# Softmax denominators in attention: all probability sums moved from the Pool engine to TensorE matmuls against ones

A Trainium2 kernel in raw Bass, reviewed for correctness before it was run.

## The reference

~~~python
import numpy as np
import jax
import jax.numpy as jnp
def _softmax(x, axis=-1):
    return jax.nn.softmax(x, axis=axis)
def _gelu(x):
    return jax.nn.gelu(x, approximate=True)
def _silu(x):
    return jax.nn.silu(x)
def _sigmoid(x):
    return jax.nn.sigmoid(x)
def _layernorm(x, axis=-1, eps=1e-05):
    m = jnp.mean(x, axis=axis, keepdims=True)
    v = jnp.var(x, axis=axis, keepdims=True)
    return (x - m) / jnp.sqrt(v + eps)
def _scatter_add(tgt, idx, src, axis=0):
    return tgt.at[idx].add(src)
def _segment_sum(src, seg, n):
    return jax.ops.segment_sum(src, seg, n)
kernel_name = 'mk_cond_seq_d2_seqx_r2_2882f8'
def setup_inputs(seed: int=0):
    np.random.seed(seed)
    _w = jnp.asarray
    def _rec_inputs():
        import jax
        import jax.numpy as jnp
        _rk = jax.random.key(seed)
        x = 7.22e-05 + 1 * jax.random.normal(jax.random.fold_in(_rk, 1), (2, 2048, 512), jnp.float32)
        _lenS = 2048 - jax.random.randint(jax.random.fold_in(_rk, 7), (2,), 0, max(1, 2048 // 4) + 1, jnp.int32)
        _lenS2 = 2048 - jax.random.randint(jax.random.fold_in(_rk, 8), (2,), 0, max(1, 2048 // 4) + 1, jnp.int32)
        cond_1024 = 0.0061147 + 1.02565 * jax.random.normal(jax.random.fold_in(_rk, 11), (2, 512), jnp.float32)
        return (x, cond_1024)
    x, cond_1024 = _rec_inputs()
    def _L0_cond_setup():
        import jax, jax.numpy as jnp
        import numpy as np
        B, L, D, NH, MLP = (4, 1024, 512, 16, 2048)
        KD = D // NH
        EPS = 1e-05
        def layer_norm(x, scale=None):
            mu = jnp.mean(x, axis=-1, keepdims=True)
            var = jnp.var(x, axis=-1, keepdims=True)
            y = (x - mu) * jax.lax.rsqrt(var + EPS)
            return y * scale if scale is not None else y
        def rotary_pos_emb(x):
            dim, seq = (x.shape[-1], x.shape[-2])
            inv_freqs = 10000.0 ** (-jnp.arange(0, dim, 2, dtype=jnp.float32) / dim)
            grid = jnp.arange(seq, dtype=jnp.float32)[:, None] * inv_freqs[None, :]
            sin = jnp.repeat(jnp.sin(grid), 2, axis=-1)
            cos = jnp.repeat(jnp.cos(grid), 2, axis=-1)
            x1, x2 = (x[..., ::2], x[..., 1::2])
            xs = jnp.stack([-x2, x1], axis=-1).reshape(x.shape)
            return x * cos + xs * sin
        key = jax.random.key(seed)
        ks = jax.random.split(key, 11)
        def lin(k, fan_in, fan_out):
            return jax.random.normal(k, (fan_in, fan_out), jnp.float32) / np.sqrt(fan_in)
        return {'x': jax.random.normal(ks[0], (B, L, D), jnp.float32), 't_emb': jax.random.normal(ks[1], (B, 1, D), jnp.float32), 'w_scale': lin(ks[2], D, D), 'w_offset': lin(ks[3], D, D), 'wq': lin(ks[4], D, D), 'wk': lin(ks[5], D, D), 'wv': lin(ks[6], D, D), 'wo': lin(ks[7], D, D), 'mlp_ln_scale': jnp.ones((D,), jnp.float32), 'w1': lin(ks[8], D, MLP), 'w2': lin(ks[9], MLP, D)}
    _L0_cond_all = _L0_cond_setup()
    _L0_cond_in = {k: v for k, v in _L0_cond_all.items() if k in ('w_scale', 'w_offset', 'wq', 'wk', 'wv', 'wo', 'mlp_ln_scale', 'w1', 'w2')}
    del _L0_cond_all
    def _L1_cond_setup():
        import jax, jax.numpy as jnp
        import numpy as np
        B, S, D = (4, 2048, 512)
        H, K = (16, 64)
        DV = 512
        FINAL = H * K
        EPS_ATT = 1e-30
        EPS_LN = 1e-06
        key = jax.random.key(seed)
        ks = jax.random.split(key, 12)
        s = 0.02
        return {'inputs': jax.random.normal(ks[0], (B, S, D), jnp.float32), 'vector': jax.random.normal(ks[1], (B, DV), jnp.float32), 'attention_weights': jax.random.normal(ks[2], (D, H), jnp.float32) * s, 'temperature': jnp.ones((1, 1, H), jnp.float32), 'values': jax.random.normal(ks[3], (D, H, K), jnp.float32) * s, 'operator': jax.random.normal(ks[4], (FINAL, DV), jnp.float32) * s, 'ff1': jax.random.normal(ks[5], (DV + D, D), jnp.float32) * s, 'ff1_bias': jnp.zeros((1, 1, D), jnp.float32), 'ff2': jax.random.normal(ks[6], (D, D), jnp.float32) * s, 'ff2_bias': jnp.zeros((1, 1, D), jnp.float32), 'ln_gamma': jnp.ones((D,), jnp.float32), 'ln_beta': jnp.zeros((D,), jnp.float32)}
    _L1_cond_all = _L1_cond_setup()
    _L1_cond_in = {k: v for k, v in _L1_cond_all.items() if k in ('attention_weights', 'temperature', 'values', 'operator', 'ff1', 'ff1_bias', 'ff2', 'ff2_bias', 'ln_gamma', 'ln_beta')}
    del _L1_cond_all
    return {'x': x, 'cond_1024': cond_1024, 'L0_cond_w_scale': _L0_cond_in['w_scale'], 'L0_cond_w_offset': _L0_cond_in['w_offset'], 'L0_cond_wq': _L0_cond_in['wq'], 'L0_cond_wk': _L0_cond_in['wk'], 'L0_cond_wv': _L0_cond_in['wv'], 'L0_cond_wo': _L0_cond_in['wo'], 'L0_cond_mlp_ln_scale': _L0_cond_in['mlp_ln_scale'], 'L0_cond_w1': _L0_cond_in['w1'], 'L0_cond_w2': _L0_cond_in['w2'], 'L1_cond_attention_weights': _L1_cond_in['attention_weights'], 'L1_cond_temperature': _L1_cond_in['temperature'], 'L1_cond_values': _L1_cond_in['values'], 'L1_cond_operator': _L1_cond_in['operator'], 'L1_cond_ff1': _L1_cond_in['ff1'], 'L1_cond_ff1_bias': _L1_cond_in['ff1_bias'], 'L1_cond_ff2': _L1_cond_in['ff2'], 'L1_cond_ff2_bias': _L1_cond_in['ff2_bias'], 'L1_cond_ln_gamma': _L1_cond_in['ln_gamma'], 'L1_cond_ln_beta': _L1_cond_in['ln_beta']}
def reference(x, cond_1024, L0_cond_w_scale, L0_cond_w_offset, L0_cond_wq, L0_cond_wk, L0_cond_wv, L0_cond_wo, L0_cond_mlp_ln_scale, L0_cond_w1, L0_cond_w2, L1_cond_attention_weights, L1_cond_temperature, L1_cond_values, L1_cond_operator, L1_cond_ff1, L1_cond_ff1_bias, L1_cond_ff2, L1_cond_ff2_bias, L1_cond_ln_gamma, L1_cond_ln_beta):
    import jax
    import jax.numpy as jnp
    def _L0_cond_ref(x, t_emb, w_scale, w_offset, wq, wk, wv, wo, mlp_ln_scale, w1, w2):
        import jax, jax.numpy as jnp
        import numpy as np
        B, L, D, NH, MLP = (4, 1024, 512, 16, 2048)
        KD = D // NH
        EPS = 1e-05
        def layer_norm(x, scale=None):
            mu = jnp.mean(x, axis=-1, keepdims=True)
            var = jnp.var(x, axis=-1, keepdims=True)
            y = (x - mu) * jax.lax.rsqrt(var + EPS)
            return y * scale if scale is not None else y
        def rotary_pos_emb(x):
            dim, seq = (x.shape[-1], x.shape[-2])
            inv_freqs = 10000.0 ** (-jnp.arange(0, dim, 2, dtype=jnp.float32) / dim)
            grid = jnp.arange(seq, dtype=jnp.float32)[:, None] * inv_freqs[None, :]
            sin = jnp.repeat(jnp.sin(grid), 2, axis=-1)
            cos = jnp.repeat(jnp.cos(grid), 2, axis=-1)
            x1, x2 = (x[..., ::2], x[..., 1::2])
            xs = jnp.stack([-x2, x1], axis=-1).reshape(x.shape)
            return x * cos + xs * sin
        b, l, d = x.shape
        scale = t_emb @ w_scale
        offset = t_emb @ w_offset
        h = layer_norm(x) * scale + offset
        q = h @ wq / jnp.sqrt(jnp.asarray(d, h.dtype))
        q = q.reshape(b, l, NH, KD).transpose(0, 2, 1, 3)
        k = (h @ wk).reshape(b, l, NH, KD).transpose(0, 2, 1, 3)
        v = (h @ wv).reshape(b, l, NH, KD).transpose(0, 2, 1, 3)
        q = rotary_pos_emb(q)
        k = rotary_pos_emb(k)
        logits = jnp.einsum('bhik,bhjk->bhij', q, k)
        a = jax.nn.softmax(logits, axis=-1)
        y = jnp.einsum('bhij,bhjv->bhiv', a, v)
        y = y.transpose(0, 2, 1, 3).reshape(b, l, d)
        x = x + y @ wo
        h2 = layer_norm(x, mlp_ln_scale)
        h2 = jax.nn.gelu(h2 @ w1) @ w2
        return x + h2
    def _L1_cond_ref(inputs, vector, attention_weights, temperature, values, operator, ff1, ff1_bias, ff2, ff2_bias, ln_gamma, ln_beta):
        import jax, jax.numpy as jnp
        import numpy as np
        B, S, D = (4, 2048, 512)
        H, K = (16, 64)
        DV = 512
        FINAL = H * K
        EPS_ATT = 1e-30
        EPS_LN = 1e-06
        att = inputs @ attention_weights
        att = att - jnp.max(att, axis=1, keepdims=True)
        att = jnp.exp(att * temperature)
        v = jnp.einsum('bsi,ihk->bshk', inputs, values)
        cumv = jnp.cumsum(v, axis=1)
        counts = jnp.arange(1, S + 1, dtype=inputs.dtype)[None, :, None]
        denom = att * counts + EPS_ATT
        attn_out = att[..., None] * cumv / denom[..., None]
        attn_out = attn_out.reshape(attn_out.shape[0], S, FINAL)
        op = attn_out @ operator + vector[:, None, :]
        concat = jnp.concatenate([inputs, op], axis=-1)
        res = jax.nn.relu(concat @ ff1 + ff1_bias)
        res = res @ ff2 + ff2_bias + inputs
        mu = jnp.mean(res, axis=-1, keepdims=True)
        var = jnp.mean(jnp.square(res - mu), axis=-1, keepdims=True)
        xhat = (res - mu) * jax.lax.rsqrt(var + EPS_LN)
        return xhat * ln_gamma + ln_beta
    x = _L0_cond_ref(x, cond_1024[:, None, :], L0_cond_w_scale, L0_cond_w_offset, L0_cond_wq, L0_cond_wk, L0_cond_wv, L0_cond_wo, L0_cond_mlp_ln_scale, L0_cond_w1, L0_cond_w2)
    x = _L1_cond_ref(x, cond_1024, L1_cond_attention_weights, L1_cond_temperature, L1_cond_values, L1_cond_operator, L1_cond_ff1, L1_cond_ff1_bias, L1_cond_ff2, L1_cond_ff2_bias, L1_cond_ln_gamma, L1_cond_ln_beta)
    return x
_drawn_inputs = setup_inputs
def setup_inputs(seed=0):
    import zlib
    import numpy as np
    out = dict(_drawn_inputs(seed))
    spreads = {'L0_cond_mlp_ln_scale': (1.0, 0.2),
     'L1_cond_temperature': (1.0, 0.6),
     'L1_cond_ff1_bias': (0.0, 0.406),
     'L1_cond_ff2_bias': (0.0, 0.1),
     'L1_cond_ln_gamma': (1.0, 0.2),
     'L1_cond_ln_beta': (0.0, 0.1)}
    factors = {'L0_cond_w_scale': 2.72,
     'L0_cond_wq': 4.127,
     'L0_cond_wk': 4.14,
     'L1_cond_attention_weights': 64.0,
     'L1_cond_values': 4.354,
     'L1_cond_operator': 4.489}
    for name, (base, spread) in spreads.items():
        noise = np.random.default_rng([zlib.crc32(name.encode()), seed]).standard_normal(out[name].shape)
        drawn = base * np.exp(spread * noise) if base else spread * noise
        out[name] = jnp.asarray(drawn.astype(out[name].dtype))
    for name, factor in factors.items():
        out[name] = (out[name] * factor).astype(out[name].dtype)
    return out
~~~

## The kernel before

This version passed the check below.

Parts that the change does not touch are left out, as marked.

~~~python
from contextlib import ExitStack
import concourse.bass as bass
import numpy as np
from concourse import mybir
F32 = mybir.dt.float32
F32R = mybir.dt.float32r
ACT = mybir.ActivationFunctionType
ALU = mybir.AluOpType
AX = mybir.AxisListType
P = 128
B, L, D = 2, 2048, 512
DC = D // P
NH, KD = 16, 32
G = P // KD
NG = NH // G
MLP = 2048
MC = MLP // P
TB = 512
NB = L // TB
TT = TB // P
LT = L // P
H2, K2 = 16, 64
HK = H2 * K2
HC = HK // P
S3 = 3 * KD
EPS1 = 1e-5
EPS2 = 1e-6
EPS_ATT = 1e-30
PR = 3
POOL_SUMS = (0, 1, 2, 4, 5, 7, 8, 10, 11, 13, 14)
PE_SUMS = tuple(k for k in range(LT) if k not in POOL_SUMS)
POOL_ROUNDS = len(POOL_SUMS) - 1
STEPS = NB * LT
AHEAD = G * TT + 2
PIECE_AT = [i * 43 // LT + (product > 0) for i in range(LT) for product in range(3)]
K_LAG = 4
Q_LAG = 3
Q_TURNS = ([(t, False, 2 * TT + i) for i, t in enumerate((3, 6, 9, 12))]
           + [(t, False, 3 * TT + i) for i, t in enumerate((17, 20, 24, 27))]
           + [(t, True, i) for i, t in enumerate((33, 36, 40, 43))]
           + [(t, True, TT + i) for i, t in enumerate((48, 51, 54, 57))])
W_AT = 44
def clear(nc, sems):
    sems = list(sems)
    with nc.Block() as block:
        @block.sync
        def _(sp):
# ... lines 48 to 54 left out
        def _(dve):
            for s in sems[2::4]:
                dve.sem_clear(s)
        @block.gpsimd
        def _(pool):
            for s in sems[3::4]:
                pool.sem_clear(s)
def phase(nc, ctx, names):
    return {n: ctx.enter_context(nc.semaphore(n)) for n in names.split()}
def setup(nc, c, a, ff1b, ps, first):
    with ExitStack() as ctx:
        def sb(name, shape, dt=F32):
            return ctx.enter_context(nc.sbuf_tensor(name, shape, dt))
# ... lines 68 to 74 left out
        with nc.Block() as block:
# ... lines 76 to 93 left out
            @block.gpsimd
            def _(pool):
                nc.gpsimd.memset(c["ident"][:], 0.0).then_inc(s["mem_set"], 1)
                nc.gpsimd.memset(c["ones"][:], 1.0).then_inc(s["mem_set"], 1)
                pool.wait_ge(s["mem_set"], 2)
                nc.gpsimd.affine_select(out=c["ident"][:], in_=c["ident"][:], compare_op=ALU.not_equal, fill=1.0,
                                        base=0, pattern=[[-1, P]], channel_multiplier=1).then_inc(s["ident_set"], 1)
                pool.wait_ge(s["ident_set"], 1)
            @block.tensor
            def _(pe):
# ... lines 104 to 113 left out
            def _(dve):
# ... lines 115 to 122 left out
                nc.vector.tensor_tensor(c["bias1"][:].rearrange("p (f b) -> p f b", b=B),
                                        ps[:, 2 * n:3 * n].rearrange("p (f b) -> p f b", b=B), b1b,
                                        ALU.add).then_inc(s["vec_out"], 1)
def norm_sequence(nc, c, a, b, s, t, ps):
    share = HC // B
# ... lines 128 to 130 left out
    with nc.Block() as block:
# ... lines 132 to 154 left out
        def _(dve):
# ... lines 156 to 161 left out
            for n in range(NB):
# ... lines 163 to 169 left out
                if n:
                    dve.wait_ge(s["root"], n)
                nc.vector.tensor_scalar(t["va"][:], t["mv"][:, :, 1], EPS1, None, ALU.add).then_inc(s["var"], 1)
                dve.wait_ge(s["root"], n + 1)
                nc.vector.reciprocal(t["rs"][:], t["sd"][:]).then_inc(s["rstd"], 1)
# ... lines 175 to 205 left out
        def _(pe):
# ... lines 207 to 226 left out
            for i in range(NB - 2, share):
                product(i)
def plan(halves, attend, prepare):
    steps, tile, turn = [], 0, {"k": 0, "q": 0}
    for b in halves:
# ... lines 232 to 270 left out
    order = [x[:2] for st in steps for x in st["turns"]]
    return steps, order
def attend_groups(nc, c, a, g, s, t, ps, halves=(0, 1), attend=True, prepare=(True, True)):
    steps, order = plan(halves, attend, prepare)
    weights = prepare[1] and 0 in halves
    mx = [ps[:, i, :] for i in range(2)]
    sT = [ps[:, 2 + i, :] for i in range(2)]
    o_ps = ps[:, 4, :]
    l_ps = ps[:, 5, :]
    pq = [ps[:, i, 0:3 * P] for i in ((6,) if attend else (6, 4))]
    near = len(pq)
    turn = ps[0:S3, 7, :]
    steps_with = {"rotate": [st for st in steps if st["rotate"]]}
    tiles = len(steps_with["rotate"])
    blocks = len(halves) * NB if attend else 0
    def added(w, h):
        n, k = w // LT, w % LT
        done = n * POOL_ROUNDS + max(1, sum(x <= k for x in POOL_SUMS) - 1)
        return (done - 1) * G + h + 1
    def summed(w):
        return sum(x % LT in PE_SUMS for x in range(w + 1))
    ends = [(at + AHEAD) // (G * TT) for at, st in enumerate(steps)
            if st["job"] and st["job"][1] % (G * TT) == G * TT - 1]
    def max_sem(m):
        return s[f"max_set{m % 2}"], 16 * G * sum(x % 2 == m % 2 for x in ends if x <= m)
    def q_kept_for(at, b, j):
        tile = j // (G * TT) * TT + j % TT
        own = [x[1] + 1 for st in steps[:at] for x in st["turns"] if x[0] == "q" and x[2:] == (b, tile)]
        return own[-1] if own else 0
    def rotated_for(at, src, i):
        own = [st["rotate"][0] for st in steps[:at] if st["rotate"] and (1 - st["b"], st["rotate"][1]) == (src, i)]
        return 2 * (own[-1] + 1) if own else 0
    clear(nc, s.values())
    with nc.Block() as block:
        @block.sync
        def _(sp):
            mx_uses, tile_at, y_at, ending = 0, 0, 0, None
            def store(i):
                sp.wait_ge(s["y_done"], i + 1)
                b, n = halves[i // NB], i % NB
                rows = a["yT"][bass.ds(g * P, P), :] if attend else None
                sp.dma_start(rows[:, b * L + n * TB:b * L + (n + 1) * TB], t["o"][:]).then_inc(s["y_stored"], 16)
            def load_tile():
                nonlocal tile_at
                if tile_at >= tiles:
                    return
                i = steps_with["rotate"][tile_at]["rotate"][1]
                nb = 1 - steps_with["rotate"][tile_at]["b"]
# ... lines 319 to 325 left out
            for at, st in enumerate(steps):
                if st["rotate"]:
                    load_tile()
                if weights and st["b"] == 0 and st["w"] in [W_AT + 2 * f for f in range(DC)]:
                    f = (st["w"] - W_AT) // 2
                    if f >= 2:
                        sp.wait_ge(s["w_lo"], 2 * (f - 1))
                    sp.dma_start(t["wraw"][:, f % 2, :],
                                 a["wqkv"][bass.ds(g + 1, 1), :, f, :].rearrange("a p n -> (a p) n"))\
                        .then_inc(s[f"w_in{f % 2}"], 16)
                if ending is not None:
                    m, n = ending
                    sp.wait_ge(s["mx_free"], mx_uses + (3 if st["job"] else 1))
                    mx_uses += 1
                    for h in range(G):
# ... lines 341 to 355 left out
            if blocks:
                sp.wait_ge(s["y_stored"], 16 * blocks)
            for m in range(2):
                if any(x % 2 == m for x in ends):
                    sp.wait_ge(s[f"max_set{m}"], 16 * G * sum(x % 2 == m for x in ends))
        @block.tensor
        def _(pe):
            mx_uses, turns = 0, 0
            def score(st, at, h):
                u = at * G + h
                if u >= 2:
                    pe.wait_ge(s["exp"], u - 1)
                b, n, k = st["b"], st["n"], st["k"]
                nc.tensor.matmul(sT[u % 2], t["kS"][0:S3 + 1, b, h, k * P:(k + 1) * P],
                                 t["qS"][0:S3 + 1, h, n * TB:(n + 1) * TB], start=True, stop=True)\
                    .then_inc(s["score"], 1)
            def maxima(st, at, k):
                nonlocal mx_uses
                b, j = st["job"]
                if k == 0:
                    if j == 0:
                        pe.wait_ge(s["k_kept"], (at // STEPS + 1) * LT if attend else LT)
                    need = q_kept_for(at, b, j)
                    if need:
                        pe.wait_ge(s["q_kept"], need)
                if mx_uses >= 2:
                    pe.wait_ge(s["mx_free"], mx_uses - 1)
                n, h, q = j // (G * TT), j // TT % G, j % TT
                nc.tensor.matmul(mx[mx_uses % 2], t["qS"][0:S3, h, n * TB + q * P:n * TB + (q + 1) * P],
                                 t["kS"][0:S3, b, h, k * TB:(k + 1) * TB], start=True, stop=True)\
                    .then_inc(s["mx_full"], 1)
                mx_uses += 1
            def turn_maxima(m, done):
                nonlocal mx_uses
                pe.wait_ge(s["neg_max"], done)
                pe.wait_ge(s["mx_free"], mx_uses - 1)
                nc.tensor.transpose(mx[mx_uses % 2][0:G * TT, 0:P], t["nm"][:, m % 2, :], c["ident"][:])\
                    .then_inc(s["mx_full"], 1)
                mx_uses += 1
            def values(w):
                n, k = w // LT, w % LT
                pe.wait_ge(s["exp"], G * (w + 1))
                if k == 0 and n:
                    pe.wait_ge(s["o_kept"], n)
                for h in range(G):
                    rows = slice(h * KD, (h + 1) * KD)
                    mm = nc.tensor.matmul(o_ps[rows, :], t["v"][:, steps[w]["b"], k, rows],
                                          t["p"][:, w % PR, h, :], start=(k == 0), stop=(k == LT - 1))
                mm.then_inc(s["pv"], 1)
            def sums(w):
                n, k = w // LT, w % LT
                if k == PE_SUMS[0] and n:
                    pe.wait_ge(s["l_kept"], n)
                for h in range(G):
                    mm = nc.tensor.matmul(l_ps[h * KD:(h + 1) * KD, :], c["ones"][:, 0:KD], t["p"][:, w % PR, h, :],
                                          start=(k == PE_SUMS[0]), stop=False)
                mm.then_inc(s["psum"], 1)
            def last_sums(n):
                pe.wait_ge(s["acc_done"], G * POOL_ROUNDS * (n + 1))
                for h in range(G):
                    mm = nc.tensor.matmul(l_ps[h * KD:(h + 1) * KD, :], c["ones"][:, 0:KD], t["acc"][:, h, :],
                                          start=False, stop=True)
                mm.then_inc(s["sum_done"], 1)
            def turn_stacks(st):
                nonlocal turns
                for x, number, _, _ in st["turns"]:
                    pe.wait_ge(s[f"{x}_split"], number + 1)
                    if turns:
                        before = order[turns - 1]
                        pe.wait_ge(s[f"{before[0]}_kept"], before[1] + 1)
                    for h in range(G):
                        mm = nc.tensor.transpose(turn[:, h * P:(h + 1) * P],
                                                 t[f"{x}_stk"][:, number % 2, h * S3:(h + 1) * S3], c["ident"][:])
                    mm.then_inc(s["turned"], 1)
                    turns += 1
            def pieces(st):
                for number, _, product in st["pieces"]:
                    if product == 0:
# ... lines 434 to 437 left out
                        if number == LT and weights:
                            pe.wait_ge(s["w_lo"], 2 * DC)
                    if product == 2:
                        pe.wait_ge(s["h_lo"], number + 1)
                    x, w = ((0, "wh"), (0, "wl"), (1, "wh"))[product]
                    for f in range(DC):
                        mm = nc.tensor.matmul(pq[number % near], t["h"][:, number % 2, x, f, :], t[w][:, f, :],
                                              start=(product == 0 and f == 0), stop=(product == 2 and f == DC - 1))
                    if product == 2:
                        mm.then_inc(s["proj"], 1)
            ended, ending = 0, None
            for at, st in enumerate(steps):
                k = st["k"]
                if attend and k == 0 and at:
                    sem, value = max_sem(at // LT)
                    pe.wait_ge(sem, value)
                for i in range(G):
                    if attend:
                        score(st, at, i)
                    if st["job"]:
                        maxima(st, at, i)
                    if i == 1:
                        if ending is not None:
                            ended += 1
                            turn_maxima(ending, ended)
                            ending = None
                        if attend and at:
                            values(at - 1)
                        turn_stacks(st)
                if attend and at and (at - 1) % LT in PE_SUMS:
                    sums(at - 1)
                if attend and at >= LT and k == 1:
                    last_sums(at // LT - 1)
                if st["job"] and st["job"][1] % (G * TT) == G * TT - 1:
                    ending = (at + AHEAD) // (G * TT)
                pieces(st)
            if attend:
                values(len(steps) - 1)
                sums(len(steps) - 1)
                last_sums(blocks - 1)
        @block.vector
        def _(dve):
            mx_uses, ended, ending = 0, 0, None
            def maxima(st, half):
                nonlocal mx_uses
                r = st["job"][1] % (G * TT)
                if r == 0 and half == 0 and ended:
                    dve.wait_ge(s["neg_max"], ended)
                for k in range(2 * half, 2 * half + 2):
                    dve.wait_ge(s["mx_full"], mx_uses + 1)
                    nc.vector.tensor_reduce(t["pm"][:, r, k:k + 1], mx[mx_uses % 2], AX.X, ALU.max)\
                        .then_inc(s["mx_free"], 1)
                    mx_uses += 1
            def end_maxima(m):
                dve.wait_ge(s["mx_free"], mx_uses)
                nc.vector.tensor_reduce(t["nm"][:, m % 2, :], t["pm"][:], AX.X, ALU.max, negate=True)\
                    .then_inc(s["neg_max"], 1)
            def keep_maxima(m):
                nonlocal mx_uses
                dve.wait_ge(s["mx_full"], mx_uses + 1)
                if m - 2 in ends:
                    sem, value = max_sem(m - 2)
                    dve.wait_ge(sem, value)
                nc.vector.tensor_copy(t["mT"][:, m % 2, :], mx[mx_uses % 2][0:G * TT, 0:P]).then_inc(s["mx_free"], 1)
                mx_uses += 1
            def rotate(number, i, nxt):
# ... lines 504 to 537 left out
            for at, st in enumerate(steps):
                if st["rotate"]:
                    rotate(*st["rotate"], 1 - st["b"])
                for half in range(2):
                    if st["job"]:
                        maxima(st, half)
                    if half == 0 and ending is not None:
                        keep_maxima(ending)
                        ending = None
                    if half == 0 and st["h_lo"] is not None:
                        split_lo(st["h_lo"])
                if st["job"] and st["job"][1] % (G * TT) == G * TT - 1:
                    ending = (at + AHEAD) // (G * TT)
                    end_maxima(ending)
                    ended += 1
                if weights and st["b"] == 0 and st["w"] in [W_AT + 2 * f + 2 for f in range(DC)]:
                    f = (st["w"] - W_AT) // 2 - 1
                    dve.wait_ge(s["w_hi"], 2 * (f + 1))
                    weights_lo(nc, t, f, s["w_lo"])
                if attend and at >= LT and 4 <= at % LT <= 4 + TT:
                    finish(at // LT - 1, at % LT - 4)
            for part in range(TT + 1 if attend else 0):
                finish(blocks - 1, part)
        @block.scalar
        def _(act):
            def exps(at, heads):
                for h in heads:
                    if at >= PR:
                        v = at - PR
                        if v % LT not in PE_SUMS:
                            act.wait_ge(s["acc_done"], added(v, h))
                        elif h == 0:
                            act.wait_ge(s["psum"], summed(v))
                        if h == 0:
                            act.wait_ge(s["pv"], v + 1)
                    act.wait_ge(s["score"], at * G + h + 1)
                    nc.scalar.activation(t["p"][:, at % PR, h, :], sT[(at * G + h) % 2], ACT.Exp)\
                        .then_inc(s["exp"], 1)
            def keep_values(n):
                act.wait_ge(s["pv"], LT * (n + 1))
                if n:
                    act.wait_ge(s["y_stored"], 16 * n)
                nc.scalar.activation(t["o"][:], o_ps, ACT.Copy).then_inc(s["o_kept"], 1)
            def keep_sums(n):
                act.wait_ge(s["sum_done"], n + 1)
                nc.scalar.activation(t["l"][:], l_ps, ACT.Copy).then_inc(s["l_kept"], 1)
            def stack_hi(x, number, r):
                if number >= 2:
                    act.wait_ge(s["turned"], order.index((x, number - 2)) + 1)
                places = slice(0, 3, 2) if x == "q" else slice(0, 2, 1)
                out = t[f"{x}_stk"][:, number % 2].rearrange("p (h m d) -> p h m d", h=G, m=3)[:, :, places, :]
                nc.scalar.activation(out.bitcast(F32R), r.unsqueeze(2).broadcast_to([P, G, 2, KD]), ACT.Copy)\
                    .then_inc(s[f"{x}_hi"], 1)
            def split_hi(number):
                act.wait_ge(s[f"h_in{number % 2}"], 16 * (number // 2 + 1))
                if number >= 2:
                    act.wait_ge(s["proj"], number - 1)
                nc.scalar.activation(t["h"][:, number % 2, 0], t["hr"][:, number % 2], ACT.Copy).then_inc(s["h_hi"], 1)
            if tiles:
                split_hi(0)
            for at, st in enumerate(steps):
                if attend:
                    exps(at, (0, 1))
                if st["rotate"]:
# ... lines 602 to 605 left out
                for x, number, src, i in st["turns"]:
                    act.wait_ge(s["turned"], order.index((x, number)) + 1)
                    dst = t["qS"][0:S3, :, i * P:(i + 1) * P] if x == "q" else t["kS"][0:S3, src, :, i * P:(i + 1) * P]
                    nc.scalar.activation(dst, turn.rearrange("r (h p) -> r h p", h=G), ACT.Copy)\
                        .then_inc(s[f"{x}_kept"], 1)
# ... lines 611 to 629 left out
                if attend and at >= LT and at % LT == 0:
                    keep_values(at // LT - 1)
                if attend and at >= LT and at % LT == 2:
                    keep_sums(at // LT - 1)
            if attend:
                keep_values(blocks - 1)
                keep_sums(blocks - 1)
        @block.gpsimd
        def _(pool):
            def stack_lo(x, number, r):
                pool.wait_ge(s[f"{x}_hi"], number + 1)
                stk = t[f"{x}_stk"][:, number % 2].rearrange("p (h m d) -> p h m d", h=G, m=3)
                place = 1 if x == "q" else 2
                nc.gpsimd.tensor_tensor(stk[:, :, place, :].bitcast(F32R), r, stk[:, :, 0, :], ALU.subtract)\
                    .then_inc(s[f"{x}_split"], 1)
            if not attend:
                nc.gpsimd.memset(t["kS"][S3:S3 + 1].bitcast(F32), 1.0).then_inc(s["ones_set"], 1)
                pool.wait_ge(s["ones_set"], 1)
            late = []
            for at, st in enumerate(steps):
                if st["k_prep"] is not None:
                    number = st["k_prep"]
                    stack_lo("k", number, t["rk"][:, number % 2, :].rearrange("p (h d) -> p h d", h=G))
                for number, src, i in late:
                    stack_lo("q", number, t["rq"][:, src, i, :].rearrange("p (h d) -> p h d", h=G))
                late = st["q_prep"]
                if attend and st["k"] in POOL_SUMS and st["k"]:
                    for h in range(G):
                        pool.wait_ge(s["exp"], at * G + h + 1)
                        if st["k"] == 1:
                            if at > LT:
                                pool.wait_ge(s["sum_done"], at // LT)
                            x = t["p"][:, (at - 1) % PR, h, :]
                        else:
                            pool.wait_ge(s["acc_done"], added(at, h) - G)
                            x = t["acc"][:, h, :]
                        nc.gpsimd.tensor_tensor(t["acc"][:, h, :], x, t["p"][:, at % PR, h, :], ALU.add)\
                            .then_inc(s["acc_done"], 1)
def weights_hi(nc, t, f, done):
    for cols, scale in ((slice(0, P), float(D) ** -0.5), (slice(P, 3 * P), 1.0)):
        nc.scalar.activation(t["wh"][:, f, cols], t["wraw"][:, f % 2, cols], ACT.Copy, scale=scale).then_inc(done, 1)
def weights_lo(nc, t, f, done):
    for cols, scale in ((slice(0, P), float(D) ** -0.5), (slice(P, 3 * P), 1.0)):
        nc.vector.scalar_tensor_tensor(out=t["wl"][:, f, cols], in0=t["wraw"][:, f % 2, cols], scalar=scale,
                                       in1=t["wh"][:, f, cols].bitcast(F32), op0=ALU.mult, op1=ALU.subtract)\
            .then_inc(done, 1)
def norm_all(nc, c, a, first):
    with ExitStack() as ctx:
        def sb(name, shape, dt=F32):
            return ctx.enter_context(nc.sbuf_tensor(name, shape, dt))
        t = dict(x=sb("x_in_sb", [P, 2, TT, D]), xn=sb("x_norm", [P, 2, TT, D]), hf=sb("h_full", [P, 4, TB]),
                 st=sb("x_stats", [P, TT, 6]), mv=sb("x_mv", [P, TT, 2]),
                 va=sb("x_var", [P, TT]), sd=sb("x_sd", [P, TT]), rs=sb("x_rstd", [P, TT]),
                 sc=sb("scale_b", [P, DC]), of=sb("offset_b", [P, DC]), ff1b=sb("ff1_low", [P, DC, D]),
                 opT=sb("opT_share", [P, DC, HK // B]), wp=sb("wp_share", [P, HC // B, D]))
        ps = ctx.enter_context(nc.psum_tensor("ps_norm", [P, 8, 512], F32))
        setup(nc, c, a, t["ff1b"], ps[:, 0, :], first)
        s = phase(nc, ctx, "x_in0 x_in1 vec_set stats aggr var root rstd xn_done turned affine op_in wp_done wp_out wp_stored "
                           "h_stored0 h_stored1 h_stored2 h_stored3")
        with nc.Fori(0, B) as b:
            norm_sequence(nc, c, a, b, s, t, ps)
def attention(nc, c, a, first):
    with ExitStack() as ctx:
        def sb(name, shape, dt=F32):
            return ctx.enter_context(nc.sbuf_tensor(name, shape, dt))
        t = dict(
            kS=sb("k_stack", [S3 + 1, B, G, L], F32R), qS=sb("q_stack", [S3 + 1, G, L], F32R),
            v=sb("v_tok", [P, B, LT, P]), rq=sb("q_rotated", [P, B, LT, P]), h=sb("h_tile", [P, 2, 2, DC, P], F32R),
            hr=sb("h_raw", [P, 2, DC, P]),
            p=sb("probs", [P, PR, G, TB]), acc=sb("prob_sums", [P, G, TB]),
            k_stk=sb("k_stk", [P, 2, G * S3]), q_stk=sb("q_stk", [P, 2, G * S3]), ra=sb("rot_a", [P, 2 * P]),
            rb=sb("rot_b", [P, 2 * P]), rk=sb("k_rotated", [P, 2, P]), pm=sb("part_max", [P, G * TT, L // TB]),
            nm=sb("neg_max_sb", [P, 2, G * TT]), mT=sb("max_turned", [G * TT, 2, P], F32R), o=sb("o_sb", [P, TB]),
            l=sb("l_sb", [P, TB]), **first)
        ps = ctx.enter_context(nc.psum_tensor("ps_att", [P, 8, 512], F32))
        names = ("h_in0 h_in1 h_hi h_lo proj rot_cos rot_sin rotated v_kept k_hi q_hi k_split q_split turned k_kept q_kept "
                 "w_in0 w_in1 w_hi w_lo mx_full mx_free neg_max max_set0 max_set1 score exp pv psum acc_done sum_done "
                 "o_kept l_kept rl y_done y_stored ones_set")
        s = phase(nc, ctx, " ".join("at_" + n for n in names.split()))
        s = {n[3:]: v for n, v in s.items()}
        attend_groups(nc, c, a, 0, s, t, ps, halves=(1,), attend=False)
        with nc.Fori(0, NG - 1) as g:
            attend_groups(nc, c, a, g, s, t, ps)
        attend_groups(nc, c, a, NG - 1, s, t, ps, prepare=(True, False))
def split_weights(nc, ctx, name, jobs, width):
    s = phase(nc, ctx, " ".join(f"{name}_{n}" for n in ("sw_in0", "sw_in1", "sw_hi", "sw_lo")))
    s = {n[len(name) + 1:]: v for n, v in s.items()}
    raw = ctx.enter_context(nc.sbuf_tensor(f"{name}_raw", [P, 2, width], F32))
    clear(nc, s.values())
    with nc.Block() as block:
        @block.sync
        def _(sp):
# ... lines 722 to 736 left out
def project_out(nc, c, a, w1h, w1l):
    with ExitStack() as ctx:
        def sb(name, shape, dt=F32):
            return ctx.enter_context(nc.sbuf_tensor(name, shape, dt))
# ... lines 741 to 749 left out
        ps = ctx.enter_context(nc.psum_tensor("ps_out", [P, 8, 512], F32))
# ... lines 751 to 757 left out
        with nc.Fori(0, B) as b:
# ... lines 759 to 763 left out
            with nc.Block() as block:
# ... lines 765 to 834 left out
                def _(dve):
# ... lines 836 to 844 left out
                    for n in range(NB):
# ... lines 846 to 861 left out
                        if n:
                            dve.wait_ge(s["root"], n)
                        nc.vector.tensor_scalar(va[:], mv[:, :, 1], EPS1, None, ALU.add).then_inc(s["var"], 1)
                        dve.wait_ge(s["root"], n + 1)
                        nc.vector.reciprocal(rs[:], sd[:]).then_inc(s["rstd"], 1)
# ... lines 867 to 905 left out
NM = NB
def mlp(nc, c, a, w1h, w1l):
    with ExitStack() as ctx:
        def sb(name, shape, dt=F32):
            return ctx.enter_context(nc.sbuf_tensor(name, shape, dt))
# ... lines 911 to 928 left out
        ps = ctx.enter_context(nc.psum_tensor("ps_mlp", [P, 8, 512], F32))
# ... lines 930 to 933 left out
        with nc.Fori(0, B * NB // NM) as it:
# ... lines 935 to 939 left out
            with nc.Block() as block:
# ... lines 941 to 1042 left out
                @block.gpsimd
                def _(pool):
                    for u in range(NM * MC):
                        pool.wait_ge(s["g_hi"], u + 1)
                        if u >= 2:
                            pool.wait_ge(s["gw"], u - 1)
                        nc.gpsimd.tensor_tensor(gl[:, u % 2, :], gf[:, u % 2, :], gh[:, u % 2, :].bitcast(F32),
                                                ALU.subtract).then_inc(s["g_lo"], 1)
# ... lines 1051 to 1111 left out
def average(nc, c, a):
    with ExitStack() as ctx:
        def sb(name, shape, dt=F32):
            return ctx.enter_context(nc.sbuf_tensor(name, shape, dt))
# ... lines 1116 to 1126 left out
        ps = ctx.enter_context(nc.psum_tensor("ps_avg", [P, 8, 512], F32))
# ... lines 1128 to 1144 left out
def average_setup(nc, ctx, a, w):
    def sb(name, shape):
        return ctx.enter_context(nc.sbuf_tensor(name, shape, F32))
    R = (B - 1) * 64 + H2
    RAW = 3
# ... lines 1150 to 1163 left out
    POOL_JOBS = (2, 3, 4, 5)
    def lows(engine, e, which, done):
        for i in which:
            src, hi, lo = jobs[i]
            e.wait_ge(s["w_hi"], i + 1)
            engine.tensor_tensor(lo, raw[:, i % RAW, 0:src.shape[1]], hi.bitcast(F32), ALU.subtract).then_inc(done, 1)
    def wait_lows(e, n):
        pooled = sum(i < n for i in POOL_JOBS)
        if n > pooled:
            e.wait_ge(s["w_lo"], n - pooled)
        if pooled:
            e.wait_ge(s["w_lo_pool"], pooled)
    clear(nc, s.values())
    with nc.Block() as block:
# ... lines 1178 to 1193 left out
        @block.gpsimd
        def _(pool):
            for x in (lg, cnt, tmp):
                nc.gpsimd.memset(x[:], 1.0).then_inc(s["filled"], 1)
            nc.gpsimd.memset(w["rst"][:].bitcast(F32), 0.0).then_inc(s["zeroed"], 1)
            lows(nc.gpsimd, pool, POOL_JOBS, s["w_lo_pool"])
        @block.scalar
        def _(act):
            for i, (src, hi, _) in enumerate(jobs):
                act.wait_ge(s[f"w_in{i % RAW}"], 16 * (i // RAW + 1))
                nc.scalar.activation(hi, raw[:, i % RAW, 0:src.shape[1]], ACT.Copy).then_inc(s["w_hi"], 1)
                if i == 0:
                    act.wait_ge(s["scale"], 1)
                    nc.scalar.activation(lg[:], lg[:], ACT.Exp, bias=nb[:], scale=tmp[:]).then_inc(s["exp"], 1)
        @block.vector
        def _(dve):
            dve.wait_ge(s["gate_in"], 16 * 2 * B)
            nc.vector.tensor_reduce(mx[:], lg[:], AX.X, ALU.max).then_inc(s["gmax"], 1)
            dve.wait_ge(s["gmax"], 1)
            nc.vector.tensor_scalar(nb[:], mx[:], tmp[:], -1.0, ALU.mult, ALU.mult).then_inc(s["scale"], 1)
            lows(nc.vector, dve, (0,), s["w_lo"])
            dve.wait_ge(s["cnt_in"], 16 * B)
            dve.wait_ge(s["exp"], 1)
            nc.vector.tensor_tensor(den[:], lg[:], cnt[:], ALU.mult).then_inc(s["cnt"], 1)
            dve.wait_ge(s["cnt"], 1)
            nc.vector.tensor_scalar(den[:], den[:], EPS_ATT, None, ALU.add).then_inc(s["gden"], 1)
            lows(nc.vector, dve, (1,), s["w_lo"])
            dve.wait_ge(s["gden"], 1)
# ... lines 1222 to 1235 left out
def average_sequence(nc, c, a, b, s, ps, w, t):
# ... lines 1237 to 1255 left out
    HALVES = (slice(0, 2), slice(2, TT))
# ... lines 1257 to 1264 left out
    with nc.Block() as block:
# ... lines 1266 to 1294 left out
        def _(pe):
# ... lines 1296 to 1320 left out
            def values(n, h):
# ... lines 1322 to 1334 left out
                nc.tensor.matmul(gate_ps, w["sel"][:, h * P:(h + 1) * P], w["rst"][:, n * TB:(n + 1) * TB],
                                 start=True, stop=True).then_inc(s["gate"], 1)
            def gated(n, h):
                v = n * HC + h
# ... lines 1339 to 1375 left out
        def _(act):
# ... lines 1377 to 1381 left out
            def relu(n):
                act.wait_ge(s["aw"], (n + 1) * (HC + 1))
                for m in range(DC):
# ... lines 1385 to 1394 left out
                    nc.scalar.activation(sh[:, m, :], af[:, u % 2, :], ACT.Copy).then_inc(s["r_hi"], 1)
            def sums(n):
                act.wait_ge(s["sel_set"], 1)
                for f in range(DC):
# ... lines 1399 to 1438 left out
        def _(dve):
# ... lines 1440 to 1452 left out
            def variance(n, js=slice(0, TT)):
# ... lines 1454 to 1456 left out
                dve.wait_ge(s["aggr"], TT * n + js.stop)
                nc.vector.tensor_scalar(t["va"][:, js], t["mv"][:, js, 1], EPS2, None, ALU.add).then_inc(s["var"], 1)
            def rstd(part, js=slice(0, TT)):
                dve.wait_ge(s["root"], part + 1)
# ... lines 1461 to 1520 left out
        @block.gpsimd
        def _(pool):
            def shifted(n, j):
                pool.wait_ge(s["ga"], n * TT + j + 1)
                nc.gpsimd.tensor_tensor(z[:, n % 2, j, :], z[:, n % 2, j, :], w["be"][:], ALU.add)\
                    .then_inc(s["o"], 1)
            for n in range(NB + 1):
                if n:
                    for m in range(DC):
                        u = (n - 1) * DC + m
                        pool.wait_ge(s["r_hi"], u + 1)
                        nc.gpsimd.tensor_tensor(sl[:, m, :], af[:, u % 2, :], sh[:, m, :].bitcast(F32),
                                                ALU.subtract).then_inc(s["r_lo"], 1)
                for f in range(DC if n < NB else 0):
                    u = n * DC + f
                    pool.wait_ge(s["c_hi"], u + 1)
                    nc.gpsimd.tensor_tensor(cl[:, f, :], cf[:, u % 2, :], ch[:, f, :].bitcast(F32), ALU.subtract)\
                        .then_inc(s["c_lo"], 1)
                for h in range(HC if n < NB else 0):
                    v = n * HC + h
                    pool.wait_ge(s["a_hi"], v + 1)
                    nc.gpsimd.tensor_tensor(al[:, v % 2, :], af[:, v % 2, :], ah[:, v % 2, :].bitcast(F32),
                                            ALU.subtract).then_inc(s["a_lo"], 1)
                    if n and h < TT:
                        shifted(n - 1, h)
                    if h >= HC - TT:
                        j = h - (HC - TT)
                        pool.wait_ge(s["z_lo"], TT * n + j + 1)
                        nc.gpsimd.tensor_tensor(z[:, n % 2, j, :], z[:, n % 2, j, :], w["b2"][:], ALU.add)\
                            .then_inc(s["zb"], 1)
                for j in range(TT if n == NB else 0):
                    shifted(n - 1, j)
def program(nc, a, stop=9):
    def scratch(name, shape):
        return nc.dram_tensor(name, shape, F32).ap()
    a = dict(a, yT=scratch("yT", (D, B * L)), hS=scratch("hS", (B * LT, P, DC, P)), wp=scratch("wp", (P, HC, D)), x1=scratch("x1", (B * L, D)),
             h2T=scratch("h2T", (DC, P, B * L)), z=scratch("z", (B * L, D)), zT=scratch("zT", (DC, P, B * L)), att=scratch("att", (H2, B * L)))
    with ExitStack() as ctx:
        def sb(name, shape, dt=F32):
            return ctx.enter_context(nc.sbuf_tensor(name, shape, dt))
        c = {"ident": sb("ident", [P, P]), "ones": sb("ones", [P, KD]), "scale": sb("scale_all", [P, DC * B]),
             "offset": sb("offset_all", [P, DC * B]), "bias1": sb("bias1_all", [P, DC * B])}
        with ExitStack() as inner:
            first = {n: inner.enter_context(nc.sbuf_tensor(name, shape, dt)) for n, name, shape, dt in (
# ... lines 1565 to 1568 left out
        if stop >= 2:
            with ExitStack() as inner:
                w1h = inner.enter_context(nc.sbuf_tensor("w1_hi", [P, DC, MLP], F32R))
                w1l = inner.enter_context(nc.sbuf_tensor("w1_lo", [P, DC, MLP], F32R))
# ... lines 1573 to 1618 left out
def kernel(**inputs):
# ... lines 1620 to 1623 left out
    for name, v in laid_out(inputs).items():
        arrays[f"in_{name}"] = v
        a[name] = nc.dram_tensor(f"in_{name}", v.shape, mybir.dt.from_np(v.dtype), kind="ExternalInput").ap()
    a["out"] = nc.dram_tensor("out", (B * L, D), F32, kind="ExternalOutput").ap()
# ... lines 1628 to 1631 left out
~~~

## The change

The softmax denominator was built partly by Pool additions into `acc` and partly by matmuls with `c["ones"]`, with a final matmul folding `acc` in. The new version lets TensorE sum every key tile: `sums(w)` runs right after `values(w)` in each step and accumulates in `l_ps` from `k == 0` to `k == LT - 1`. One semaphore, `psum`, now tells ScalarE both when a `probs` slot is free and when a block's sums are complete. Pool keeps only its stack work, and the `acc` buffer and two semaphores go away.

~~~diff
--- before.py
+++ after.py
@@ -26,11 +26,8 @@
 EPS1 = 1e-5
 EPS2 = 1e-6
 EPS_ATT = 1e-30
 PR = 3
-POOL_SUMS = (0, 1, 2, 4, 5, 7, 8, 10, 11, 13, 14)
-PE_SUMS = tuple(k for k in range(LT) if k not in POOL_SUMS)
-POOL_ROUNDS = len(POOL_SUMS) - 1
 STEPS = NB * LT
 AHEAD = G * TT + 2
 PIECE_AT = [i * 43 // LT + (product > 0) for i in range(LT) for product in range(3)]
 K_LAG = 4
@@ -282,14 +279,8 @@
     turn = ps[0:S3, 7, :]
     steps_with = {"rotate": [st for st in steps if st["rotate"]]}
     tiles = len(steps_with["rotate"])
     blocks = len(halves) * NB if attend else 0
-    def added(w, h):
-        n, k = w // LT, w % LT
-        done = n * POOL_ROUNDS + max(1, sum(x <= k for x in POOL_SUMS) - 1)
-        return (done - 1) * G + h + 1
-    def summed(w):
-        return sum(x % LT in PE_SUMS for x in range(w + 1))
     ends = [(at + AHEAD) // (G * TT) for at, st in enumerate(steps)
             if st["job"] and st["job"][1] % (G * TT) == G * TT - 1]
     def max_sem(m):
         return s[f"max_set{m % 2}"], 16 * G * sum(x % 2 == m % 2 for x in ends if x <= m)
@@ -403,20 +394,14 @@
                                           t["p"][:, w % PR, h, :], start=(k == 0), stop=(k == LT - 1))
                 mm.then_inc(s["pv"], 1)
             def sums(w):
                 n, k = w // LT, w % LT
-                if k == PE_SUMS[0] and n:
+                if k == 0 and n:
                     pe.wait_ge(s["l_kept"], n)
                 for h in range(G):
                     mm = nc.tensor.matmul(l_ps[h * KD:(h + 1) * KD, :], c["ones"][:, 0:KD], t["p"][:, w % PR, h, :],
-                                          start=(k == PE_SUMS[0]), stop=False)
+                                          start=(k == 0), stop=(k == LT - 1))
                 mm.then_inc(s["psum"], 1)
-            def last_sums(n):
-                pe.wait_ge(s["acc_done"], G * POOL_ROUNDS * (n + 1))
-                for h in range(G):
-                    mm = nc.tensor.matmul(l_ps[h * KD:(h + 1) * KD, :], c["ones"][:, 0:KD], t["acc"][:, h, :],
-                                          start=False, stop=True)
-                mm.then_inc(s["sum_done"], 1)
             def turn_stacks(st):
                 nonlocal turns
                 for x, number, _, _ in st["turns"]:
                     pe.wait_ge(s[f"{x}_split"], number + 1)
@@ -462,20 +447,16 @@
                             turn_maxima(ending, ended)
                             ending = None
                         if attend and at:
                             values(at - 1)
+                            sums(at - 1)
                         turn_stacks(st)
-                if attend and at and (at - 1) % LT in PE_SUMS:
-                    sums(at - 1)
-                if attend and at >= LT and k == 1:
-                    last_sums(at // LT - 1)
                 if st["job"] and st["job"][1] % (G * TT) == G * TT - 1:
                     ending = (at + AHEAD) // (G * TT)
                 pieces(st)
             if attend:
                 values(len(steps) - 1)
                 sums(len(steps) - 1)
-                last_sums(blocks - 1)
         @block.vector
         def _(dve):
             mx_uses, ended, ending = 0, 0, None
             def maxima(st, half):
@@ -562,15 +543,10 @@
         def _(act):
             def exps(at, heads):
                 for h in heads:
                     if at >= PR:
-                        v = at - PR
-                        if v % LT not in PE_SUMS:
-                            act.wait_ge(s["acc_done"], added(v, h))
-                        elif h == 0:
-                            act.wait_ge(s["psum"], summed(v))
                         if h == 0:
-                            act.wait_ge(s["pv"], v + 1)
+                            act.wait_ge(s["psum"], at - PR + 1)
                     act.wait_ge(s["score"], at * G + h + 1)
                     nc.scalar.activation(t["p"][:, at % PR, h, :], sT[(at * G + h) % 2], ACT.Exp)\
                         .then_inc(s["exp"], 1)
             def keep_values(n):
@@ -578,9 +554,9 @@
                 if n:
                     act.wait_ge(s["y_stored"], 16 * n)
                 nc.scalar.activation(t["o"][:], o_ps, ACT.Copy).then_inc(s["o_kept"], 1)
             def keep_sums(n):
-                act.wait_ge(s["sum_done"], n + 1)
+                act.wait_ge(s["psum"], LT * (n + 1))
                 nc.scalar.activation(t["l"][:], l_ps, ACT.Copy).then_inc(s["l_kept"], 1)
             def stack_hi(x, number, r):
                 if number >= 2:
                     act.wait_ge(s["turned"], order.index((x, number - 2)) + 1)
@@ -652,20 +628,8 @@
                     stack_lo("k", number, t["rk"][:, number % 2, :].rearrange("p (h d) -> p h d", h=G))
                 for number, src, i in late:
                     stack_lo("q", number, t["rq"][:, src, i, :].rearrange("p (h d) -> p h d", h=G))
                 late = st["q_prep"]
-                if attend and st["k"] in POOL_SUMS and st["k"]:
-                    for h in range(G):
-                        pool.wait_ge(s["exp"], at * G + h + 1)
-                        if st["k"] == 1:
-                            if at > LT:
-                                pool.wait_ge(s["sum_done"], at // LT)
-                            x = t["p"][:, (at - 1) % PR, h, :]
-                        else:
-                            pool.wait_ge(s["acc_done"], added(at, h) - G)
-                            x = t["acc"][:, h, :]
-                        nc.gpsimd.tensor_tensor(t["acc"][:, h, :], x, t["p"][:, at % PR, h, :], ALU.add)\
-                            .then_inc(s["acc_done"], 1)
 def weights_hi(nc, t, f, done):
     for cols, scale in ((slice(0, P), float(D) ** -0.5), (slice(P, 3 * P), 1.0)):
         nc.scalar.activation(t["wh"][:, f, cols], t["wraw"][:, f % 2, cols], ACT.Copy, scale=scale).then_inc(done, 1)
 def weights_lo(nc, t, f, done):
@@ -695,16 +659,16 @@
         t = dict(
             kS=sb("k_stack", [S3 + 1, B, G, L], F32R), qS=sb("q_stack", [S3 + 1, G, L], F32R),
             v=sb("v_tok", [P, B, LT, P]), rq=sb("q_rotated", [P, B, LT, P]), h=sb("h_tile", [P, 2, 2, DC, P], F32R),
             hr=sb("h_raw", [P, 2, DC, P]),
-            p=sb("probs", [P, PR, G, TB]), acc=sb("prob_sums", [P, G, TB]),
+            p=sb("probs", [P, PR, G, TB]),
             k_stk=sb("k_stk", [P, 2, G * S3]), q_stk=sb("q_stk", [P, 2, G * S3]), ra=sb("rot_a", [P, 2 * P]),
             rb=sb("rot_b", [P, 2 * P]), rk=sb("k_rotated", [P, 2, P]), pm=sb("part_max", [P, G * TT, L // TB]),
             nm=sb("neg_max_sb", [P, 2, G * TT]), mT=sb("max_turned", [G * TT, 2, P], F32R), o=sb("o_sb", [P, TB]),
             l=sb("l_sb", [P, TB]), **first)
         ps = ctx.enter_context(nc.psum_tensor("ps_att", [P, 8, 512], F32))
         names = ("h_in0 h_in1 h_hi h_lo proj rot_cos rot_sin rotated v_kept k_hi q_hi k_split q_split turned k_kept q_kept "
-                 "w_in0 w_in1 w_hi w_lo mx_full mx_free neg_max max_set0 max_set1 score exp pv psum acc_done sum_done "
+                 "w_in0 w_in1 w_hi w_lo mx_full mx_free neg_max max_set0 max_set1 score exp pv psum "
                  "o_kept l_kept rl y_done y_stored ones_set")
         s = phase(nc, ctx, " ".join("at_" + n for n in names.split()))
         s = {n[3:]: v for n, v in s.items()}
         attend_groups(nc, c, a, 0, s, t, ps, halves=(1,), attend=False)
~~~

## The check

The check is the build for the chip, then a run in the instruction-level simulator with its race detector on. The run must end, and the outputs must be finite and agree with the reference within bounds. The ways it can end:

A. it passes
B. a data race: two accesses to the same memory (SBUF, PSUM or DRAM) that nothing orders, a PSUM bank conflict among them
C. a semaphore race: a wait that different increments can meet, or an increment or clear that is not ordered with a wait and can change what the wait sees
D. deadlock or hang: instructions wait on each other for ever, whether the build finds the cycle, the simulator stops, or the run times out
E. NaN or inf turns up in an output or on the way
F. wrong values: finite, but they differ from the reference by more than the check allows
G. a read of memory that was never written or still holds another tile's data, or an access out of bounds
H. the build refuses the kernel: no space, an operand or instruction that the hardware rules do not allow, or a check of the builder such as low-precision accumulation
I. the chip stops the program with an error

## The review, before the run

**Release of `p` slots (safe).** `exps` rewrites slot `at % PR` after `act.wait_ge(s["psum"], at - PR + 1)`.
- `sums(w)` increments `psum` once per step, so this value means `sums(at - 3)` is done.
- `values(at - 3)` precedes it on the same engine. The Trainium skill's TensorE page says matmuls start and complete in program order, so dropping the `pv` wait loses nothing.
- Pool no longer reads `p`.

**Accumulation flags (safe).** Each head writes its own 32-row quadrant of bank 5. `start` is set only at `k == 0` and `stop` at `k == LT - 1`. No other group shares those quadrants.

**Counts (safe as totals).** `psum` reaches `LT * blocks`. `keep_sums(n)` waits for `LT * (n + 1)`, which is exactly the last tile of block n. After the loop, the final `values`, `sums` and `keep_sums(blocks - 1)` match.

**Removed names (safe as far as shown).** `acc`, `acc_done`, `sum_done`, `added`, `summed` and the tuples are gone from every shown use. Pool keeps `stack_lo`, which now waits less. SBUF use falls by 8 KiB per partition.

**Numerics (safe).** The same fp32 operands are summed in PSUM instead of partly on Pool.

**Reuse of `l_ps` between blocks (least trusted).** PE must not restart bank 5 before ScalarE has copied it, and `if k == 0 and n: pe.wait_ge(s["l_kept"], n)` guards that. The order is protected, so there is no race. The question is whether the wait can be met.

Previously the guarded tile was `PE_SUMS[0]`, which is 3. Its matmul was issued in PE step `n*LT + 4`. The copy is issued by ScalarE under `at % LT == 2`, in step `n*LT + 2`, so the wait came later than the copy.

Now the guarded tile is 0. `sums(at - 1)` for w = `n*LT` is issued in PE step `n*LT + 1`, inside the head loop at `i == 1`. The ScalarE line `if attend and at >= LT and at % LT == 2: keep_sums(at // LT - 1)` lies outside every hunk; both neighbouring hunks carry the offset -24, so it is unchanged.

With n = 1 and LT = 16:
- PE step 17 issues scores u = 68 and 69, and then `values(16)`. That one passes, because `keep_values(0)` runs in ScalarE step 16 and needs only `pv >= 16`, met by `values(15)` in PE step 16.
- PE then enters `sums(16)` and waits for `l_kept >= 1`. Scores 70 and 71, and all of step 18, are behind this wait.
- The only increment of `l_kept` is in `keep_sums(0)`, in ScalarE step 18. That step begins with `exps(at, (0, 1))`, whose head 0 waits for `score >= 73`.
- PE has issued only 70 scores, and the 73rd is the first score of step 18. The exponentials of heads 2 and 3 of step 17 already need 71 and 72.

PE waits for `l_kept` from ScalarE, and ScalarE waits for `score` from PE. The data for the copy is complete, since `psum` reached 16 in PE step 16, but ScalarE never arrives at the instruction. This is the unsatisfiable set of waits that the skill's page on debugging hangs lists first.

No left-out line can break the cycle unless it also increments `l_kept`, and the shown block structure gives no reason to expect that. Moving the copy to `at % LT == 1` would not help either if heads 2 and 3 run before it. It has to sit beside `keep_values` at `at % LT == 0`.

The preparatory call with `attend=False` issues no sums and gets through. The first attending group stops at the start of its second query block, before any bad output is written.

Chances: A 3%, B 1%, C 1%, D 93%, E 0.5%, F 0.5%, G 0.5%, H 0.5%, I 0%.

Forecast: D

## The result

The version deadlocked.

~~~text
DeadlockException: Deadlock detected!
simulate(): machine quiescent with 38 timeline(s) still parked — deadlock:
  core 0 I-2085: parked on SemWait { wait: SyncWait { sync_type: semaphore, id: 133, ant_name: Some("at_h_lo"), wait_mode: sem_ge_imm, wait_value: Some(8), wait_reg: None }, receive_overhead_ns: 0 }
  core 0 I-2833: parked on DeviceAcquire { device: Engine { engine: PE, component: WAIT_STAGE }, role: OTHER, parts: DeviceParts { mask: 65535, mode: 0 } }
  core 0 I-2833: parked on SemWait { wait: SyncWait { sync_type: semaphore, id: 160, ant_name: Some("at_l_kept"), wait_mode: sem_ge_imm, wait_value: Some(1), wait_reg: None }, receive_overhead_ns: 29 }
  core 0 I-2834: parked on DeviceAcquire { device: Engine { engine: PE, component: WAIT_STAGE }, role: OTHER, parts: DeviceParts { mask: 65535, mode: 0 } }
  core 0 I-2835: parked on DeviceAcquire { device: Engine { engine: PE, component: WAIT_STAGE }, role: OTHER, parts: DeviceParts { mask: 65535, mode: 0 } }
  core 0 I-2836: parked on DeviceAcquire { device: Engine { engine: PE, component: WAIT_STAGE }, role: OTHER, parts: DeviceParts { mask: 65535, mode: 0 } }
  core 0 I-2838: parked on DeviceAcquire { device: Engine { engine: PE, component: WAIT_STAGE }, role: OTHER, parts: DeviceParts { mask: 65535, mode: 0 } }
  core 0 I-6713: parked on SemWait { wait: SyncWait { sync_type: semaphore, id: 150, ant_name: Some("at_mx_full"), wait_mode: sem_ge_imm, wait_value: Some(72), wait_reg: None }, receive_overhead_ns: 7 }
  core 0 I-6715: parked on DeviceAcquire { device: Engine { engine: DVE, component: WAIT_STAGE }, role: OTHER, parts: DeviceParts { mask: 65535, mode: 0 } }
  core 0 I-6717: parked on DeviceAcquire { device: Engine { engine: DVE, component: WAIT_STAGE }, role: OTHER, parts: DeviceParts { mask: 65535, mode: 0 } }
  core 0 I-8279: parked on SemWait { wait: SyncWait { sync_type: semaphore, id: 143, ant_name: Some("at_turned"), wait_mode: sem_ge_imm, wait_value: Some(10), wait_reg: None }, receive_overhead_ns: 8 }
  core 0 I-8281: parked on DeviceAcquire { device: Engine { engine: Activation, component: WAIT_STAGE }, role: OTHER, parts: DeviceParts { mask: 65535, mode: 0 } }
  core 0 I-8283: parked on DeviceAcquire { device: Engine { engine: Activation, component: WAIT_STAGE }, role: OTHER, parts: DeviceParts { mask: 65535, mode: 0 } }
  core 0 I-8285: parked on DeviceAcquire { device: Engine { engine: Activation, component: WAIT_STAGE }, role: OTHER, parts: DeviceParts { mask: 65535, mode: 0 } }
[cut]
~~~

## The repair

A later version passed the same check. Against the failing version:

~~~diff
--- before.py
+++ after.py
@@ -599,19 +599,18 @@
                     stack_hi("q", number, t["rq"][:, src, i, :].rearrange("p (h d) -> p h d", h=G))
                 if weights and st["b"] == 0 and st["w"] in [W_AT + 2 * f + 1 for f in range(DC)]:
                     f = (st["w"] - W_AT) // 2
                     act.wait_ge(s[f"w_in{f % 2}"], 16 * (f // 2 + 1))
                     if f == 0:
                         act.wait_ge(s["proj"], LT)
                     weights_hi(nc, t, f, s["w_hi"])
                 if attend and at >= LT and at % LT == 0:
                     keep_values(at // LT - 1)
-                if attend and at >= LT and at % LT == 2:
                     keep_sums(at // LT - 1)
             if attend:
                 keep_values(blocks - 1)
                 keep_sums(blocks - 1)
         @block.gpsimd
         def _(pool):
             def stack_lo(x, number, r):
                 pool.wait_ge(s[f"{x}_hi"], number + 1)
                 stk = t[f"{x}_stk"][:, number % 2].rearrange("p (h m d) -> p h m d", h=G, m=3)
~~~

## Why

**The lines.** The change put `sums(at - 1)` inside PE's head loop and moved its guard to the first key tile: `if k == 0 and n: pe.wait_ge(s["l_kept"], n)`. The copy that raises `l_kept` stayed under ScalarE's `if attend and at >= LT and at % LT == 2:`.

**Code order, with LT = 16, G = 4, n = 1.**
- PE step 17, at `i == 1`, runs `values(16)`, then `sums(16)`, then `turn_stacks(st)`. Heads 2 and 3 of step 17 and all of step 18 come later.
- ScalarE step 17 runs `exps(at, (0, 1))`, then waits for its turns. Its step 18 begins with `exps(at, (0, 1))` and ends with `keep_sums(0)`, the first shown increment of `l_kept`.

So the waiter is `sums(16)` in PE step 17 and the holder is `keep_sums(0)` in ScalarE step 18. To reach the holder, ScalarE needs transposes and scores that PE issues only after the waiter. PE waits for ScalarE and ScalarE waits for PE.

**The message.**
- PE is parked on `at_l_kept` at value 1, which is n = 1.
- The Vector engine is parked on `at_mx_full` at 72. Assume a maxima job in every step so far (`plan` is partly left out). Steps 0 to 16 give 68 and the one `turn_maxima` gives 1. Step 17 gives two more by `i == 1`, which makes 71. The 72nd is head 2 of step 17, right behind `sums(16)`.
- ScalarE is parked on `at_turned` at 10. That transpose comes from `turn_stacks`, which follows `sums(16)`. `Q_TURNS` has an entry beginning with 17, which fits a turn in that step. The part of `plan` that would confirm it is left out.
- The `DeviceAcquire` lines for PE, DVE and Activation are parked on the engine's wait stage, which fits instructions queued behind a blocked one.

**Why the earlier version ran.** `PE_SUMS[0]` was 3, so the guarded matmul was `sums(19)`, issued in PE step 20. `last_sums(0)` was issued in PE step 17 and the copy in ScalarE step 18. The wait came after the copy.

**The repair.** It deletes one line, the `at % LT == 2` test, so `keep_sums(at // LT - 1)` falls under `at % LT == 0` after `keep_values`. The copy is now in ScalarE step 16. It waits for `psum >= 16`, and `sums(15)` supplies that in PE step 16. Nothing it needs is behind the `l_kept` wait of PE step 17.

This is a cure. The guard on `l_ps` is still there, and the later version passed the same check with the race detector on. An earlier copy into `t["l"]` is ordered after the previous block where `keep_values` waits for `y_stored`. That relies on `finish` and its `y_done`, which are left out.

**What had no part.** The removal of `acc`, `acc_done` and `sum_done`, the thinner Pool stream, the `stop` flag and the single `psum` wait in `exps` are not in the cycle and are unchanged by the repair. Placing `sums` inside the head loop decided where in step 17 PE stopped. At the end of step 17 the wait would still precede step 18's scores, so the cycle would remain (not run).

**Not settled.** The message does not name the engine or code line of the `at_h_lo` waiter. `h_lo` appears to be raised by the stalled Vector engine's `split_lo`, so that wait is probably a consequence. The message also does not say which group was running. The first attending call is the natural reading, since every such call would stop the same way. The list of 38 timelines is cut.

## On a chip

The chip would hang too: the cycle is in the program's own semaphore waits and does not depend on timing. This rests on the code and on "Debugging Trainium Hangs" in the Trainium skill, which lists an unsatisfiable set of semaphore waits as a cause of kernel hangs; a timeout at execution is what to expect there (not run).

## The review in hindsight

The review was right in cause and letter. The deciding step was to ask, after finding `l_ps` protected, "whether the wait can be met", and then to place both sides in steps: the guard in PE step 17, the copy in ScalarE step 18. It also checked that the `at % LT == 2` line lay outside every hunk. It placed the cure beside `keep_values`, which is where the repair put it.

One detail stops short of the first blocked wait. The review wrote that ScalarE step 18 "begins with `exps(at, (0, 1))`, whose head 0 waits for `score >= 73`", and closed with "ScalarE waits for `score` from PE". The run shows ScalarE parked earlier, on `at_turned` at 10. The diff shows `turn_stacks(st)` directly after the new `sums(at - 1)`, and ScalarE's loop waits on `turned` before it moves on. Following that line could have found the earlier wait, though whether step 17 has a turn is in the left-out part of `plan`. The cycle is the same either way.

"It has to sit beside `keep_values`" claims too much. A copy placed in ScalarE step 17 directly after `exps(at, (0, 1))` would need nothing behind the guard either (not run). Delaying the guarded sum is less free: with `PR = 3`, `exps` of step 19 waits for `psum` from `sums(16)`, so a guarded sum as late as PE step 20, where the earlier version had its own, would stop the kernel at that wait instead (not run).

## What to carry to other kernels

When a change makes an engine wait earlier, find the instruction that raises that semaphore and write down the loop step of both sides. Then list everything the raising engine must get through first, and check that none of it, directly or through a third engine, stands behind the new wait in the waiting engine's stream. A guard that rules out a race can still be impossible to satisfy, and totals of increments that match do not show that the wait can be met.
